# A change to a kernel

A Trainium2 kernel in raw Bass. Each change is traced through the code before it is run; then its result is given, and at the end why.

## The inputs

From the reference program:

~~~python
kernel_name = 'mk_adj_resnorm_d1_adj_r2_546442'
_drawn_inputs = setup_inputs
def setup_inputs(seed: int=0):
    np.random.seed(seed)
    _w = jnp.asarray
    def _rec_inputs():
        import jax
        import jax.numpy as jnp
        _gk = jax.random.key(seed)
        x = 7.22e-05 + 1 * jax.random.normal(jax.random.fold_in(_gk, 1), (16, 512, 256), jnp.float32)
        _w = (1.0 + jnp.arange(512, dtype=jnp.float32)) ** (-0.5)
        _w = _w / _w.mean()
        _pij = jnp.clip(0.0078125 * _w[:, None] * _w[None, :], 0.0, 1.0)
        _a = jax.random.uniform(jax.random.fold_in(_gk, 2), (512, 512)) < _pij
        _a = jnp.logical_or(_a, jnp.swapaxes(_a, -1, -2))
        _a = jnp.logical_or(_a, jnp.eye(512, dtype=bool))
        _af = _a.astype(jnp.float32)
        _af = _af * jax.random.uniform(jax.random.fold_in(_gk, 3), (512, 512), jnp.float32, 0.05, 0.00390622)
        adj = _af
        return (x, adj)
    x, adj = _rec_inputs()
    def _L0_gnn_setup():
        import jax, jax.numpy as jnp
        import numpy as np
        B, N, D, T = (64, 128, 256, 3)
        def _lin(v, W, b):
            return jnp.einsum('...i,oi->...o', v, W) + b
        key = jax.random.key(seed)
        ks = jax.random.split(key, 12)
        s2 = 1.0 / np.sqrt(2 * D)
        s1 = 1.0 / np.sqrt(D)
        return {'x': jax.random.normal(ks[0], (B, N, D), jnp.float32), 'in_mat': jax.random.uniform(ks[1], (N, N), jnp.float32) / N, 'out_mat': jax.random.uniform(ks[2], (N, N), jnp.float32) / N, 'w3_w': jax.random.normal(ks[3], (D, 2 * D), jnp.float32) * s2, 'w3_b': jnp.zeros((D,), jnp.float32), 'u3_w': jax.random.normal(ks[4], (D, D), jnp.float32) * s1, 'u3_b': jnp.zeros((D,), jnp.float32), 'w4_w': jax.random.normal(ks[5], (D, 2 * D), jnp.float32) * s2, 'w4_b': jnp.zeros((D,), jnp.float32), 'w5_w': jax.random.normal(ks[6], (D, 2 * D), jnp.float32) * s2, 'w5_b': jnp.zeros((D,), jnp.float32), 'u5_w': jax.random.normal(ks[7], (D, D), jnp.float32) * s1, 'u5_b': jnp.zeros((D,), jnp.float32)}
    _L0_gnn_all = _L0_gnn_setup()
    _L0_gnn_in = {k: v for k, v in _L0_gnn_all.items() if k in ('w3_w', 'w3_b', 'u3_w', 'u3_b', 'w4_w', 'w4_b', 'w5_w', 'w5_b', 'u5_w', 'u5_b')}
    del _L0_gnn_all
    return {'x': x, 'adj': adj, 'L0_gnn_w3_w': _L0_gnn_in['w3_w'], 'L0_gnn_w3_b': _L0_gnn_in['w3_b'], 'L0_gnn_u3_w': _L0_gnn_in['u3_w'], 'L0_gnn_u3_b': _L0_gnn_in['u3_b'], 'L0_gnn_w4_w': _L0_gnn_in['w4_w'], 'L0_gnn_w4_b': _L0_gnn_in['w4_b'], 'L0_gnn_w5_w': _L0_gnn_in['w5_w'], 'L0_gnn_w5_b': _L0_gnn_in['w5_b'], 'L0_gnn_u5_w': _L0_gnn_in['u5_w'], 'L0_gnn_u5_b': _L0_gnn_in['u5_b']}
def setup_inputs(seed=0):
    import zlib
    import numpy as np
    out = dict(_drawn_inputs(seed))
    spreads = {'L0_gnn_w3_b': (0.0, 0.46),
     'L0_gnn_u3_b': (0.0, 0.406),
     'L0_gnn_w4_b': (0.0, 0.8),
     'L0_gnn_w5_b': (0.0, 0.1),
     'L0_gnn_u5_b': (0.0, 0.1)}
    factors = {'L0_gnn_w3_w': 2.889, 'L0_gnn_w4_w': 7.03}
    for name, (base, spread) in spreads.items():
        noise = np.random.default_rng([zlib.crc32(name.encode()), seed]).standard_normal(out[name].shape)
        drawn = base * np.exp(spread * noise) if base else spread * noise
        out[name] = jnp.asarray(drawn.astype(out[name].dtype))
    for name, factor in factors.items():
        out[name] = (out[name] * factor).astype(out[name].dtype)
    return out
~~~

## The kernel

This version passes the check below. Parts that the changes do not touch are left out, as marked.

~~~python
from contextlib import ExitStack
import concourse.bass as bass
from concourse import mybir
P = 128
F32 = mybir.dt.float32
F32R = mybir.dt.float32r
ALU = mybir.AluOpType
ACT = mybir.ActivationFunctionType
STEPS = 3
EPS = 1e-5
WARM_PRODUCTS = 9
def gated_graph_resnorm(nc, B, N, D, x, x_t, adj_t, u3_t, w4_t, w3_t, w5_t, u5_t, biases, out):
    C = N // P
    K = D // P
    PAIRS = B // 2
    UNITS = 2 * STEPS
    Q = P // 32
    E = 32
    QF = C * D // Q
    assert N == 512 and K == 2 and C * D == K * N
    with ExitStack() as ctx:
        def sb(name, shape, dt=F32):
            return ctx.enter_context(nc.sbuf_tensor(name, shape, dt))
        def sem(name):
            return ctx.enter_context(nc.semaphore(name))
        ps_agg = ctx.enter_context(nc.psum_tensor("ps_agg", [P, K, N], F32))
        ps_r = ctx.enter_context(nc.psum_tensor("ps_r", [P, K, N], F32))
        ps_z = ctx.enter_context(nc.psum_tensor("ps_z", [P, K, N], F32))
        ps_v = ctx.enter_context(nc.psum_tensor("ps_v", [P, K, N], F32))
        ps_turned = [t[:, k, 0:D] for t in (ps_agg, ps_z) for k in range(K)]
        assert len(ps_turned) == C
        x_all = sb("x_all", [P, B, C * D])
        xt = sb("xt", [P, 2, K, N])
        adj_raw = x_all[:, B - 2:B, :].rearrange("p b f -> p (b f)").rearrange("p (c n) -> p c n", n=N)
        names = ["u3", "w4", "w3", "w5", "u5"]
        halves = {"u3": 1, "w4": 2, "w3": 2, "w5": 2, "u5": 1}
        w_dram = {"u3": u3_t, "w4": w4_t, "w3": w3_t, "w5": w5_t, "u5": u5_t}
        w_raw = {w: x_all[:, B - 3 - n, 0:halves[w] * K * D].rearrange("p (a k d) -> p a k d", k=K, d=D)
                 for n, w in enumerate(names)}
        bias_raw = sb("bias_raw", [P, 5, K])
        bias = sb("bias", [P, 3, K])
        identity = sb("identity", [P, P])
        adj_head, adj_rest = sb("adj_head", [P, C, N], F32R), sb("adj_rest", [P, C, N], F32R)
        w_head = {w: sb(f"{w}_head", [P, K, D], F32R) for w in names}
        w_rest = {w: sb(f"{w}_rest", [P, K, D], F32R) for w in names}
        hn_head, hn_rest = (sb(n, [P, 2, C, D], F32R) for n in ("hn_head", "hn_rest"))
        ht_head, ht_rest = (sb(n, [P, 2, K, N], F32R) for n in ("ht_head", "ht_rest"))
        a_head, a_rest = (sb(n, [P, K, N], F32R) for n in ("a_head", "a_rest"))
        rh_head, rh_rest = (sb(n, [P, K, N], F32R) for n in ("rh_head", "rh_rest"))
        ht = sb("ht", [P, 2, K, N])
        h_blocks = sb("h_blocks", [P, Q, K * C * E])
        hn = sb("hn", [P, Q, QF])
        u3h = sb("u3h", [P, K, N])
        r = sb("r", [P, K, N])
        rh = sb("rh", [P, K, N])
        z = sb("z", [P, K, N])
        v = sb("v", [P, K, N])
        stats = sb("stats", [P, 2, C, 6])
        mean_var = sb("mean_var", [P, 2, C, 2])
        var_eps = sb("var_eps", [P, 2, C])
        eps = sb("eps", [P, C])
        minus_half = sb("minus_half", [P, C])
        rstd = sb("rstd", [P, 2, C])
# ... lines 64 to 66 left out
        xt_landed = [sem("xt_even_landed"), sem("xt_odd_landed")]
        adj_landed = [sem(f"adj{c}_landed") for c in range(C)]
        w_landed = {w: sem(f"{w}_landed") for w in names}
        bias_landed = sem("bias_landed")
        out_stored = sem("out_stored")
# ... lines 72 to 75 left out
        turned = sem("turned")
# ... lines 77 to 89 left out
        z_done = sem("z_done")
        v_done = sem("v_done")
        a_head_ready = sem("a_head_ready")
        a_rest_ready = sem("a_rest_ready")
        u3_copied = sem("u3_copied")
        r_ready = sem("r_ready")
        rh_ready = sem("rh_ready")
        rh_head_ready = sem("rh_head_ready")
        rh_rest_ready = sem("rh_rest_ready")
        z_summed = sem("z_summed")
        z_ready = sem("z_ready")
        v_ready = sem("v_ready")
        v_minus_h = sem("v_minus_h")
        v_times_z = sem("v_times_z")
        h_ready = sem("h_ready")
        blocks_ready = sem("blocks_ready")
        hn_moved = sem("hn_moved")
        y_ready = sem("y_ready")
        stats_ready = sem("stats_ready")
        moments_ready = sem("moments_ready")
# ... lines 110 to 117 stand in the diff
            def load_x(pair, parity):
                sp.dma_start(x_all[:, bass.ds(2 * pair + parity, 1), :],
                             x[bass.ds(2 * pair + parity, 1), :, :].rearrange("b p f -> p b f"),
                             ).then_inc(x_landed[parity], 16)
            def load_xt(pair, parity):
                sp.dma_start(xt[:, parity, :, :],
                             xt_dram[bass.ds(2 * pair + parity, 1), :, :, :].rearrange("b p k n -> p (b k) n"),
                             ).then_inc(xt_landed[parity], 16)
            def store(pair, parity):
                sp.wait_ge(out_ready, 2 * pair + parity + 1)
                sp.dma_start(out[bass.ds(2 * pair + parity, 1), :, :].rearrange("b p f -> p b f"),
                             x_all[:, bass.ds(2 * pair + parity, 1), :],
                             ).then_inc(out_stored, 16)
            def load_next(pair):
                for parity in range(2):
                    sp.wait_ge(x_landed[parity], 16 * (pair + 1))
                    load_x(pair + 1, parity)
                    sp.wait_ge(h_ready, 2 * (UNITS * pair + parity + 1))
                    load_xt(pair + 1, parity)
            for c in range(C):
                sp.dma_start(adj_raw[:, c, :], adj_dram[:, c, :]).then_inc(adj_landed[c], 16)
                if c == 0:
                    load_x(0, 0)
            load_xt(0, 0)
            for w in names:
                sp.dma_start(w_raw[w].rearrange("p a k d -> p (a k d)"), w_dram[w]
                             ).then_inc(w_landed[w], 16)
                if w == "u3":
                    sp.dma_start(bias_raw[:, :, :].rearrange("p b k -> p (b k)"), biases
                                 ).then_inc(bias_landed, 16)
            load_x(0, 1)
            load_xt(0, 1)
            load_next(0)
            with sp.Fori(1, PAIRS - 1) as pair:
# ... lines 152 to 161 stand in the diff
            nc.gpsimd.memset(minus_half[:, :], -0.5).then_inc(constants_set, 1)
            nc.gpsimd.memset(eps[:, :], EPS).then_inc(constants_set, 1)
            pool.wait_ge(constants_set, 3)
            nc.gpsimd.affine_select(out=identity[:, :], in_=identity[:, :], compare_op=ALU.not_equal,
                                    fill=1.0, base=0, pattern=[[-1, P]], channel_multiplier=1
                                    ).then_inc(identity_ready, 1)
            def inverse_deviation(graph, parity):
                pool.wait_ge(moments_ready, graph + 1)
                nc.gpsimd.tensor_tensor(var_eps[:, parity, :], mean_var[:, parity, :, 1], eps[:, :], ALU.add
                                        ).then_inc(eps_added, 1)
# ... lines 172 to 180 stand in the diff
                nc.tensor.matmul(acc, lhs_head, rhs_head, start=first, stop=False, skip_group_check=joins)
                nc.tensor.matmul(acc, lhs_head, rhs_rest, start=False, stop=False, skip_group_check=joins)
                return nc.tensor.matmul(acc, lhs_rest, rhs_head, start=False, stop=last, skip_group_check=joins)
            def aggregate(parity, k, c, state, adjacency):
# ... lines 185 to 195 stand in the diff
                setup = very_first = first_pair and k_unit == 0
                pe.wait_ge(hn_head_ready, u + 1)
                if setup:
                    for c in range(C):
                        pe.wait_ge(adj_head_ready, c + 1)
                        for k in range(K):
                            aggregate(parity, k, c, hn_head, adj_head)
                        pe.wait_ge(adj_rest_ready, c + 1)
                        for k in range(K):
                            aggregate(parity, k, c, hn_head, adj_rest)
                for k in range(K):
                    if not setup:
                        for c in range(C):
                            aggregate(parity, k, c, hn_head, adj_head)
                            aggregate(parity, k, c, hn_head, adj_rest)
                    if k == 0:
                        pe.wait_ge(hn_rest_ready, u + 1)
                    for c in range(C):
                        last = aggregate(parity, k, c, hn_rest, adj_head)
                    last.then_inc(agg_done, 1)
                pe.wait_ge(ht_head_ready, u + 1)
                pe.wait_ge(ht_rest_ready, u + 1)
                if setup:
                    pe.wait_ge(w_head_ready, 1)
                    pe.wait_ge(w_rest_ready, 1)
                else:
                    pe.wait_ge(r_ready, 2 * u)
                for o in range(K):
                    for k in range(K):
# ... lines 225 to 230 stand in the diff
                for o in range(K):
                    pe.wait_ge(u3_copied, 2 * u + o + 1)
                    for k in range(K):
                        if o == 0:
                            pe.wait_ge(a_head_ready, 2 * u + k + 1)
                            pe.wait_ge(a_rest_ready, 2 * u + k + 1)
                        last = weigh("w4", ps_r, a_head, a_rest, k, o, last=k == K - 1, joins=True)
                    last.then_inc(r_done, 1)
# ... lines 239 to 250 stand in the diff
                else:
# ... lines 252 to 258 stand in the diff
                for o in range(K):
                    for k in range(K):
                        if o == 0:
                            pe.wait_ge(rh_head_ready, 2 * u + k + 1)
                            pe.wait_ge(rh_rest_ready, 2 * u + k + 1)
                        last = weigh("u5", ps_v, rh_head, rh_rest, k, o, last=k == K - 1)
                    last.then_inc(v_done, 1)
            pe.wait_ge(warm_ready, 1)
            for _ in range(WARM_PRODUCTS):
# ... lines 268 to 283 stand in the diff
                n = names.index(w)
                if halves[w] == 2:
                    act.wait_ge(w_summed, n)
                else:
                    act.wait_ge(w_landed[w], 16)
                nc.scalar.copy(w_head[w][:, :, :], w_raw[w][:, 0, :, :]).then_inc(w_head_ready, 1)
            def candidate(u):
                for o in range(K):
                    act.wait_ge(v_done, 2 * u - 1 + o)
                    nc.scalar.activation(v[:, o, :], ps_v[:, o, :], ACT.Tanh, bias=bias[:, 2, o:o + 1]
                                         ).then_inc(v_ready, 1)
            def aggregation_head(u, k):
                act.wait_ge(agg_done, 2 * u + k + 1)
                nc.scalar.copy(a_head[:, k, :], ps_agg[:, k, :]).then_inc(a_head_ready, 1)
# ... lines 298 to 309 stand in the diff
                very_first = isinstance(i, int) and i == 0 and k_unit == 0
                ended = k_unit in (0, UNITS - 1)
                following = not (last_pair and k_unit == UNITS - 1)
                pair = i if k_unit == 0 else i + 1
                if not very_first:
                    candidate(u)
                aggregation_head(u, 0)
                if not ended:
                    act.wait_ge(h_ready, 2 * u)
                    nc.scalar.copy(ht_head[:, other, :, :], ht[:, other, :, :]).then_inc(ht_head_ready, 1)
# ... lines 320 to 333 stand in the diff
                    act.wait_ge(r_done, 2 * u + o + 1)
                    nc.scalar.activation(r[:, o, :], ps_r[:, o, :], ACT.Sigmoid, bias=bias[:, 1, o:o + 1]
# ... lines 336 to 356 stand in the diff
                act.wait_ge(adj_landed[c], 16)
                nc.scalar.copy(adj_head[:, c, :], adj_raw[:, c, :]).then_inc(adj_head_ready, 1)
            split_x_t(0, 0)
            weight_head("u3")
            weight_head("w4")
            act.wait_ge(bias_ready, 3)
            for k_unit in range(UNITS):
                unit(0, k_unit)
            with act.Fori(1, PAIRS - 1) as i:
                for k_unit in range(UNITS):
# ... lines 367 to 373 stand in the diff
                return nc.vector.tensor_tensor(out_, whole, head.bitcast(F32), ALU.subtract)
            def aggregation_rest(u, k):
                dve.wait_ge(a_head_ready, 2 * u + k + 1)
                rest(a_rest[:, k, :], ps_agg[:, k, :], a_head[:, k, :]).then_inc(a_rest_ready, 1)
            def split_x_t(pair, parity):
                dve.wait_ge(ht_head_ready, UNITS * pair + parity + 1)
                rest(ht_rest[:, parity, :, :], xt[:, parity, :, :], ht_head[:, parity, :, :]
                     ).then_inc(ht_rest_ready, 1)
            def by_chunk(t, parity):
                return t[:, parity, :, :].rearrange("p c (f e) -> p f c e", e=E)
            def nodes_head(whole, parity):
                nc.vector.tensor_scalar(by_chunk(hn_head, parity), whole, 1.0, None, ALU.mult
                                        ).then_inc(hn_head_ready, 1)
            def nodes_rest(whole, parity, n):
                dve.wait_ge(hn_head_ready, n)
                rest(by_chunk(hn_rest, parity), whole, by_chunk(hn_head, parity)).then_inc(hn_rest_ready, 1)
            def as_rows(whole):
                return whole.rearrange("p (f c e) -> p f c e", c=C, e=E)
            def x_head(pair, parity):
                dve.wait_ge(x_landed[parity], 16 * (pair + 1))
                nodes_head(as_rows(rows(pair, parity)), parity)
            def x_rest(pair, parity):
                nodes_rest(as_rows(rows(pair, parity)), parity, UNITS * pair + parity + 1)
            def split_hn(u, parity):
                whole = as_rows(hn[:, :, :].rearrange("p q f -> p (q f)"))
                dve.wait_ge(hn_moved, u)
                nodes_head(whole, parity)
                nodes_rest(whole, parity, u + 2)
            def adjacency_rest(c):
                dve.wait_ge(adj_head_ready, c + 1)
                rest(adj_rest[:, c, :], adj_raw[:, c, :], adj_head[:, c, :]).then_inc(adj_rest_ready, 1)
            def weight_sum(w):
                dve.wait_ge(w_landed[w], 16)
                nc.vector.tensor_tensor(w_raw[w][:, 0, :, :], w_raw[w][:, 0, :, :], w_raw[w][:, 1, :, :],
                                        ALU.add).then_inc(w_summed, 1)
            def weight_rest(w):
                n = names.index(w)
                dve.wait_ge(w_head_ready, n + 1)
                rest(w_rest[w][:, :, :], w_raw[w][:, 0, :, :], w_head[w][:, :, :]).then_inc(w_rest_ready, 1)
            def less_state(u, o, h):
                dve.wait_ge(v_ready, 2 * u - 1 + o)
                nc.vector.tensor_tensor(v[:, o, :], v[:, o, :], h[:, o, :], ALU.subtract).then_inc(v_minus_h, 1)
            def times_z(u, o):
                dve.wait_ge(v_minus_h, 2 * u - 1 + o)
                dve.wait_ge(z_ready, 2 * u - 1 + o)
                nc.vector.tensor_tensor(v[:, o, :], v[:, o, :], z[:, o, :], ALU.mult).then_inc(v_times_z, 1)
            def plus_state(u, o, h, parity):
                dve.wait_ge(v_times_z, 2 * u - 1 + o)
                nc.vector.tensor_tensor(ht[:, parity, o, :], v[:, o, :], h[:, o, :], ALU.add).then_inc(h_ready, 1)
            def new_state(u, h, parity):
                less_state(u, 0, h)
                times_z(u, 0)
                less_state(u, 1, h)
                plus_state(u, 0, h, parity)
                times_z(u, 1)
                plus_state(u, 1, h, parity)
            def transpose_blocks(u, parity):
                dve.wait_ge(h_ready, 2 * u)
                nc.vector.transpose(h_blocks[:, :, :].rearrange("p j (f e) -> p j f e", e=E),
                                    ht[:, parity, :, :].rearrange("p k n -> p (k n)")
                                    .rearrange("p (f j i) -> p j f i", j=Q, i=E)).then_inc(blocks_ready, 1)
            def rows(pair, parity):
                return x_all[:, bass.ds(2 * pair + parity, 1), :].rearrange("p b f -> p (b f)")
            def chunk(y, c):
# ... lines 438 to 443 stand in the diff
                y = rows(pair, parity)
                for c in range(C):
                    last = nc.vector.bn_stats(stats[:, parity, c, :], chunk(y, c))
                last.then_inc(stats_ready, 1)
            def moments(parity):
                for c in range(C):
                    last = nc.vector.bn_aggr(mean_var[:, parity, c, :], stats[:, parity, c, :])
                last.then_inc(moments_ready, 1)
            def normalise(pair, parity):
                y = rows(pair, parity)
                dve.wait_ge(rstd_ready, 2 * pair + parity + 1)
                for c in range(C):
                    last = nc.vector.tensor_scalar(chunk(y, c), chunk(y, c), mean_var[:, parity, c, 0:1],
                                                   rstd[:, parity, c:c + 1], ALU.subtract, ALU.mult)
# ... lines 458 to 463 stand in the diff
                first_pair = isinstance(i, int) and i == 0
                very_first = first_pair and k_unit == 0
                ended = k_unit in (0, UNITS - 1)
                following = not (last_pair and k_unit == UNITS - 1)
                pair = i if k_unit == 0 else i + 1
                h_before = state((k_unit - 1) % UNITS)
                normed = k_unit < 2 and not first_pair
                if not very_first:
                    new_state(u, h_before, other)
                aggregation_rest(u, 0)
                if not very_first:
                    transpose_blocks(u, other)
                if normed:
                    dve.wait_ge(y_ready, 2 * i - 1 + k_unit)
                aggregation_rest(u, 1)
                if normed:
                    statistics(i - 1, parity)
                    dve.wait_ge(stats_ready, 2 * i - 1 + k_unit)
                if not ended:
                    dve.wait_ge(ht_head_ready, u + 2)
                    rest(ht_rest[:, other, :, :], ht[:, other, :, :], ht_head[:, other, :, :]
                         ).then_inc(ht_rest_ready, 1)
                elif following and not very_first:
                    split_x_t(pair, other)
                if very_first:
                    weight_sum("w3")
                    weight_rest("w3")
                    weight_sum("w5")
                if normed:
                    moments(parity)
                if ended and following and not very_first:
# ... lines 495 to 500 stand in the diff
                    if very_first and k == 0:
                        weight_rest("w5")
                for k in range(K):
                    dve.wait_ge(rh_head_ready, 2 * u + k + 1)
                    rest(rh_rest[:, k, :], rh[:, k, :], rh_head[:, k, :]).then_inc(rh_rest_ready, 1)
                if very_first:
                    weight_rest("u5")
                if normed:
                    normalise(i - 1, parity)
                dve.wait_ge(z_done, u + 1)
                dve.wait_ge(u3_copied, 2 * u + 2)
                nc.vector.tensor_tensor(z[:, :, :], ps_z[:, :, :], u3h[:, :, :], ALU.add).then_inc(z_summed, 1)
                if not ended:
                    split_hn(u, other)
                elif very_first:
# ... lines 516 to 518 left out
                else:
                    residual(u, i if k_unit else i - 1, other)
            nc.vector.memset(zero[:, :], 0.0).then_inc(zero_ready, 1)
            nc.vector.memset(a_head[:, 0, :].bitcast(mybir.dt.uint32), 0).then_inc(warm_ready, 1)
            adjacency_rest(0)
            x_head(0, 0)
            for c in range(1, C):
                adjacency_rest(c)
            x_rest(0, 0)
            split_x_t(0, 0)
            dve.wait_ge(bias_landed, 16)
            for n, (b, c) in enumerate(((0, 1), (2, 1), (3, 4))):
                nc.vector.tensor_tensor(bias[:, n, :], bias_raw[:, b, :], bias_raw[:, c, :], ALU.add
                                        ).then_inc(bias_ready, 1)
            weight_rest("u3")
            weight_sum("w4")
            weight_rest("w4")
            for k_unit in range(UNITS):
                unit(0, k_unit)
            with dve.Fori(1, PAIRS - 1) as i:
                for k_unit in range(UNITS):
# ... lines 540 to 563 stand in the diff
    import concourse.bacc as bacc
    from concourse.bass_utils import run_bass_kernel_spmd
    B, N, D = x.shape
    C, K, Q, E = N // P, D // P, P // 32, 32
    x, adj = np.asarray(x), np.asarray(adj)
    def weights(w):
        w = np.asarray(w)
        return np.ascontiguousarray(w.T.reshape(-1, P, D).transpose(1, 0, 2).reshape(P, -1))
    def aggregation_weights(w):
        w = np.asarray(w)
        return weights(w.reshape(D, -1, K, Q, E).transpose(0, 1, 3, 2, 4).reshape(D, -1))
    arrays = {
        "x": np.ascontiguousarray(x.reshape(B, P, C, K, Q, E).transpose(0, 1, 4, 3, 2, 5).reshape(B, P, -1)),
        "x_t": np.ascontiguousarray(x.reshape(B, P, C, D).transpose(0, 3, 2, 1).reshape(B, D, N)),
        "adj_t": np.ascontiguousarray(adj.reshape(P, C, N).transpose(2, 1, 0).reshape(N, N)),
        "u3_t": weights(L0_gnn_u3_w),
        "w4_t": aggregation_weights(L0_gnn_w4_w),
        "w3_t": aggregation_weights(L0_gnn_w3_w),
        "w5_t": aggregation_weights(L0_gnn_w5_w),
        "u5_t": weights(L0_gnn_u5_w),
        "biases": np.ascontiguousarray(
            np.stack([np.asarray(b) for b in (L0_gnn_w3_b, L0_gnn_u3_b, L0_gnn_w4_b, L0_gnn_w5_b, L0_gnn_u5_b)])
            .reshape(5, D // P, P).transpose(2, 0, 1).reshape(P, -1)),
    }
    nc = bacc.Bacc("TRN2", target_bir_lowering=False, num_devices=1)
    args = [nc.dram_tensor(f"in_{n}", a.shape, F32, kind="ExternalInput").ap() for n, a in arrays.items()]
# ... lines 590 to 594 stand in the diff
~~~

## The check

Each version is built for the chip and then run in the instruction-level simulator with its race detector on. The run must end, and the outputs must be finite and agree with the reference within bounds. A version can fail by a data race, a semaphore race, a deadlock, NaN or inf, wrong values, a read of memory that it has not written, or a refusal by the build. The simulator fills memory that was never written with NaN and refuses most reads of bytes that still belong to an earlier tile.

## Change 1, to the kernel above

~~~diff
--- before.py
+++ after.py
@@ -110,8 +110,23 @@
         eps_added = sem("eps_added")
         rstd_ready = sem("rstd_ready")
         out_ready = sem("out_ready")
+        dve_moved = sem("dve_moved")
+        last_sum_ready = sem("last_sum_ready")
+        zh_ready = sem("zh_ready")
+        kept_ready = sem("kept_ready")
+        vz_ready = sem("vz_ready")
+        last_y_ready = sem("last_y_ready")
+        last_eps_added = sem("last_eps_added")
+        last_rstd_ready = sem("last_rstd_ready")
         xt_dram = x_t.rearrange("b (k p) n -> b p k n", p=P)
         adj_dram = adj_t.rearrange("(p c) n -> p c n", c=C)
+        LAST = UNITS * PAIRS - 1
+        HALVES = 2
+        HN = N // HALVES
+        CH = C // HALVES
+        def half_cols(half):
+            return slice(half * HN, (half + 1) * HN)
+        kept = xt[:, 0, :, :]
         block = ctx.enter_context(nc.Block())
         @block.sync
         def _(sp):
@@ -152,10 +167,14 @@
                 store(pair - 1, 0)
                 store(pair - 1, 1)
                 load_next(pair)
-            for pair in (PAIRS - 2, PAIRS - 1):
-                store(pair, 0)
-                store(pair, 1)
-            sp.wait_ge(out_stored, 16 * B)
+            store(PAIRS - 2, 0)
+            store(PAIRS - 2, 1)
+            store(PAIRS - 1, 0)
+            for half in range(HALVES):
+                part = slice(half * CH * D, (half + 1) * CH * D)
+                sp.wait_ge(out_ready, B + half)
+                sp.dma_start(out[B - 1, :, part], x_all[:, B - 1, part]).then_inc(out_stored, 16)
+            sp.wait_ge(out_stored, 16 * (B - 1 + HALVES))
         @block.gpsimd
         def _(pool):
             nc.gpsimd.memset(identity[:, :], 0.0).then_inc(constants_set, 1)
@@ -172,9 +191,25 @@
                 pool.wait_ge(eps_added, graph + 1)
                 nc.gpsimd.tensor_tensor(rstd[:, parity, :], var_eps[:, parity, :], minus_half[:, :], ALU.pow
                                         ).then_inc(rstd_ready, 1)
-            with pool.Fori(0, PAIRS) as pair:
+            with pool.Fori(0, PAIRS - 1) as pair:
                 inverse_deviation(2 * pair, 0)
                 inverse_deviation(2 * pair + 1, 1)
+            pool.wait_ge(xt_landed[1], 16 * PAIRS)
+            pool.wait_ge(h_ready, 2 * (LAST - 1))
+            for k in range(K):
+                nc.gpsimd.tensor_tensor(kept[:, k, :], xt[:, 1, k, :], ht[:, 1, k, :], ALU.add).then_inc(last_sum_ready, 1)
+            for k in range(K):
+                pool.wait_ge(z_ready, 2 * LAST + k + 1)
+                nc.gpsimd.tensor_tensor(u3h[:, k, :], z[:, k, :], ht[:, 1, k, :], ALU.mult).then_inc(zh_ready, 1)
+                pool.wait_ge(last_sum_ready, k + 1)
+                pool.wait_ge(zh_ready, k + 1)
+                nc.gpsimd.tensor_tensor(kept[:, k, :], kept[:, k, :], u3h[:, k, :], ALU.subtract).then_inc(kept_ready, 1)
+            inverse_deviation(B - 2, 0)
+            for half in range(HALVES):
+                part = slice(half * CH, (half + 1) * CH)
+                pool.wait_ge(last_eps_added, half + 1)
+                nc.gpsimd.tensor_tensor(rstd[:, 1, part], var_eps[:, 1, part], minus_half[:, part], ALU.pow
+                                        ).then_inc(last_rstd_ready, 1)
         @block.tensor
         def _(pe):
             def product(acc, lhs_head, lhs_rest, rhs_head, rhs_rest, first, last=False, joins=False):
@@ -185,11 +220,33 @@
                 return nc.tensor.matmul(ps_agg[:, k, :], state[:, parity, c, k * P:(k + 1) * P], adjacency[:, c, :],
                                         start=c == 0 and state is hn_head and adjacency is adj_head,
                                         stop=c == C - 1 and state is hn_rest)
-            def weigh(w, acc, head, rest, k, o, first=False, last=False, joins=False):
+            def weigh(w, acc, head, rest, k, o, first=False, last=False, joins=False, nodes=slice(0, N)):
                 cols = slice(o * P, (o + 1) * P)
-                return product(acc[:, o, :], w_head[w][:, k, cols], w_rest[w][:, k, cols],
-                               head[:, k, :], rest[:, k, :], first, last, joins)
-            def unit(i, k_unit):
+                return product(acc[:, o, nodes], w_head[w][:, k, cols], w_rest[w][:, k, cols],
+                               head[:, k, nodes], rest[:, k, nodes], first, last, joins)
+            def update_gate(u, parts):
+                if not (isinstance(u, int) and u == 0):
+                    pe.wait_ge(z_summed, u)
+                for o in range(K):
+                    for k in range(K):
+                        if parts == K and o == 0:
+                            pe.wait_ge(a_head_ready, 2 * u + k + 1)
+                            pe.wait_ge(a_rest_ready, 2 * u + k + 1)
+                        last = weigh("w3", ps_z, a_head, a_rest, k, o, first=k == 0, last=k == K - 1)
+                    if o >= K - parts:
+                        last.then_inc(z_done, 1)
+            def last_candidate(u):
+                for half in range(HALVES):
+                    for k in range(K):
+                        if half == 0:
+                            pe.wait_ge(rh_head_ready, 2 * u + k + 1)
+                            pe.wait_ge(rh_rest_ready, 2 * u + k + 1)
+                        for o in range(K):
+                            last = weigh("u5", ps_v, rh_head, rh_rest, k, o, last=k == K - 1, joins=True,
+                                         nodes=half_cols(half))
+                            if k == K - 1:
+                                last.then_inc(v_done, 1)
+            def unit(i, k_unit, final=False):
                 u = UNITS * i + k_unit
                 parity = k_unit % 2
                 first_pair = isinstance(i, int) and i == 0
@@ -225,6 +282,8 @@
                         last = weigh("u3", ps_r, ht_head[:, parity], ht_rest[:, parity], k, o,
                                      first=k == 0, last=k == K - 1)
                     last.then_inc(u3_done, 1)
+                if final:
+                    update_gate(u, K)
                 if setup:
                     pe.wait_ge(w_head_ready, 2)
                     pe.wait_ge(w_rest_ready, 2)
@@ -239,12 +298,8 @@
                 if setup:
                     pe.wait_ge(w_head_ready, 3)
                     pe.wait_ge(w_rest_ready, 3)
-                else:
-                    pe.wait_ge(z_summed, u)
-                for o in range(K):
-                    for k in range(K):
-                        last = weigh("w3", ps_z, a_head, a_rest, k, o, first=k == 0, last=k == K - 1)
-                last.then_inc(z_done, 1)
+                if not final:
+                    update_gate(u, 1)
                 if setup:
                     pe.wait_ge(w_head_ready, 4)
                     pe.wait_ge(w_rest_ready, 4)
@@ -252,7 +307,10 @@
                     pe.wait_ge(v_ready, 2 * u)
                 for o in range(K):
                     for k in range(K):
-                        weigh("w5", ps_v, a_head, a_rest, k, o, first=k == 0)
+                        weigh("w5", ps_v, a_head, a_rest, k, o, first=k == 0, joins=final)
+                if final:
+                    last_candidate(u)
+                    return
                 if setup:
                     pe.wait_ge(w_head_ready, 5)
                     pe.wait_ge(w_rest_ready, 5)
@@ -268,16 +326,18 @@
                 nc.tensor.matmul(ps_v[:, 0, :], a_head[:, 0, 0:P], a_head[:, 0, :], start=True, stop=True)
             for k_unit in range(UNITS):
                 unit(0, k_unit)
-            with pe.Fori(1, PAIRS) as i:
+            with pe.Fori(1, PAIRS - 1) as i:
                 for k_unit in range(UNITS):
                     unit(i, k_unit)
+            for k_unit in range(UNITS):
+                unit(PAIRS - 1, k_unit, final=k_unit == UNITS - 1)
             pe.wait_ge(identity_ready, 1)
-            pe.wait_ge(h_ready, 2 * UNITS * PAIRS)
             for c in range(C):
                 for k in range(K):
-                    last = nc.tensor.transpose(ps_turned[c][:, k * P:(k + 1) * P], ht[:, 1, k, c * P:(c + 1) * P],
-                                               identity[:, :])
-                last.then_inc(turned, 1)
+                    if c % CH == 0:
+                        pe.wait_ge(last_y_ready, K * (c // CH) + k + 1)
+                    nc.tensor.transpose(ps_turned[c][:, k * P:(k + 1) * P], v[:, k, c * P:(c + 1) * P],
+                                        identity[:, :]).then_inc(turned, 1)
         @block.scalar
         def _(act):
             def weight_head(w):
@@ -298,12 +358,18 @@
             def split_x_t(pair, parity):
                 act.wait_ge(xt_landed[parity], 16 * (pair + 1))
                 nc.scalar.copy(ht_head[:, parity, :, :], xt[:, parity, :, :]).then_inc(ht_head_ready, 1)
-            def move(n, count):
+            def move(n, count, last=False):
                 for m in range(n, n + count):
                     q, j = m // Q, m % Q
-                    last = nc.scalar.copy(hn[E * j:E * (j + 1), q, :], h_blocks[E * q:E * (q + 1), j, :])
-                if n + count == Q * Q:
-                    last.then_inc(hn_moved, 1)
+                    moved = nc.scalar.copy(hn[E * j:E * (j + 1), q, :], h_blocks[E * q:E * (q + 1), j, :])
+                if last:
+                    moved.then_inc(hn_moved, 1)
+            def gate(u, parts):
+                for o in range(K):
+                    if o < parts:
+                        act.wait_ge(z_summed, u + o + 1)
+                    nc.scalar.activation(z[:, o, :], z[:, o, :], ACT.Sigmoid, bias=bias[:, 0, o:o + 1]
+                                         ).then_inc(z_ready, 1)
             def unit(i, k_unit, last_pair=False):
                 u = UNITS * i + k_unit
                 other = 1 - k_unit % 2
@@ -320,14 +386,19 @@
                 elif following and not very_first:
                     split_x_t(pair, other)
                 aggregation_head(u, 1)
+                final = last_pair and k_unit == UNITS - 1
                 if not very_first:
                     act.wait_ge(blocks_ready, u)
                     move(0, 2)
                 for o in range(K):
                     act.wait_ge(u3_done, 2 * u + o + 1)
                     nc.scalar.copy(u3h[:, o, :], ps_r[:, o, :]).then_inc(u3_copied, 1)
-                    if not very_first:
+                    if final:
+                        move(2 + 2 * o, 2, last=o == K - 1)
+                    elif not very_first:
                         move(2 + 3 * o, 3)
+                if final:
+                    gate(u, 2)
                 if very_first:
                     weight_head("w3")
                 for o in range(K):
@@ -336,21 +407,20 @@
                                          ).then_inc(r_ready, 1)
                     if very_first and o == 0:
                         weight_head("w5")
-                    elif o == 0:
+                    elif o == 0 and not final:
                         move(8, 2)
                 for k in range(K):
                     act.wait_ge(rh_ready, 2 * u + k + 1)
                     nc.scalar.copy(rh_head[:, k, :], rh[:, k, :]).then_inc(rh_head_ready, 1)
                 if very_first:
                     weight_head("u5")
+                if final:
+                    return
                 if not very_first:
-                    move(10, 6)
+                    move(10, 6, last=True)
                 else:
                     split_x_t(pair, other)
-                act.wait_ge(z_summed, u + 1)
-                for o in range(K):
-                    nc.scalar.activation(z[:, o, :], z[:, o, :], ACT.Sigmoid, bias=bias[:, 0, o:o + 1]
-                                         ).then_inc(z_ready, 1)
+                gate(u, 1)
             act.wait_ge(zero_ready, 1)
             nc.scalar.activation(table_use[:, :], zero[:, :], ACT.Sigmoid)
             for c in range(C):
@@ -367,7 +437,11 @@
                     unit(i, k_unit)
             for k_unit in range(UNITS):
                 unit(PAIRS - 1, k_unit, last_pair=True)
-            candidate(UNITS * PAIRS)
+            for half in range(HALVES):
+                for o in range(K):
+                    act.wait_ge(v_done, 2 * LAST + K * half + o + 1)
+                    nc.scalar.activation(v[:, o, half_cols(half)], ps_v[:, o, half_cols(half)], ACT.Tanh,
+                                         bias=bias[:, 2, o:o + 1]).then_inc(v_ready, 1)
         @block.vector
         def _(dve):
             def rest(out_, whole, head):
@@ -438,6 +512,8 @@
                 return y.rearrange("p (f c e) -> p f c e", c=C, e=E)[:, :, c, :]
             def residual(u, pair, parity):
                 y = rows(pair, parity)
+                if isinstance(u, int) and u == LAST:
+                    dve.wait_ge(dve_moved, 1)
                 dve.wait_ge(hn_moved, u)
                 nc.vector.tensor_tensor(y, hn[:, :, :].rearrange("p q f -> p (q f)"), y, ALU.add).then_inc(y_ready, 1)
             def statistics(pair, parity):
@@ -458,6 +534,70 @@
                 last.then_inc(out_ready, 1)
             def state(k_unit):
                 return xt[:, k_unit % 2, :, :] if k_unit < 2 else ht[:, k_unit % 2, :, :]
+            def gate_sum(u, o):
+                dve.wait_ge(z_done, u + o + 1)
+                dve.wait_ge(u3_copied, 2 * u + o + 1)
+                nc.vector.tensor_tensor(z[:, o, :], ps_z[:, o, :], u3h[:, o, :], ALU.add).then_inc(z_summed, 1)
+            def reset_state(u, k, h):
+                dve.wait_ge(r_ready, 2 * u + k + 1)
+                nc.vector.tensor_tensor(rh[:, k, :], r[:, k, :], h[:, k, :], ALU.mult).then_inc(rh_ready, 1)
+            def reset_rest(u, k):
+                dve.wait_ge(rh_head_ready, 2 * u + k + 1)
+                rest(rh_rest[:, k, :], rh[:, k, :], rh_head[:, k, :]).then_inc(rh_rest_ready, 1)
+            def finish(u, h):
+                for m in range(6, Q * Q):
+                    q, j = m // Q, m % Q
+                    last = nc.vector.tensor_copy(hn[E * j:E * (j + 1), q, :], h_blocks[E * q:E * (q + 1), j, :])
+                last.then_inc(dve_moved, 1)
+                gate_sum(u, 0)
+                residual(u, PAIRS - 1, 0)
+                gate_sum(u, 1)
+                dve.wait_ge(y_ready, B - 1)
+                statistics(PAIRS - 1, 0)
+                reset_state(u, 0, h)
+                dve.wait_ge(stats_ready, B - 1)
+                moments(0)
+                reset_state(u, 1, h)
+                reset_rest(u, 0)
+                reset_rest(u, 1)
+                normalise(PAIRS - 1, 0)
+                for half in range(HALVES):
+                    last_state(half)
+                for half in range(HALVES):
+                    last_moments(half)
+                for half in range(HALVES):
+                    last_normalise(half)
+            def last_state(half):
+                cols = half_cols(half)
+                for k in range(K):
+                    dve.wait_ge(v_ready, 2 * LAST + K * half + k + 1)
+                    nc.vector.tensor_tensor(v[:, k, cols], v[:, k, cols], z[:, k, cols], ALU.mult).then_inc(vz_ready, 1)
+                for k in range(K):
+                    if half == 0:
+                        dve.wait_ge(kept_ready, k + 1)
+                    dve.wait_ge(vz_ready, K * half + k + 1)
+                    nc.vector.tensor_tensor(v[:, k, cols], v[:, k, cols], kept[:, k, cols], ALU.add
+                                            ).then_inc(last_y_ready, 1)
+            def last_moments(half):
+                part = slice(half * CH, (half + 1) * CH)
+                for c in range(half * CH, (half + 1) * CH):
+                    dve.wait_ge(turned, K * (c + 1))
+                    last = nc.vector.bn_stats(stats[:, 1, c, :], ps_turned[c])
+                last.then_inc(stats_ready, 1)
+                dve.wait_ge(stats_ready, B - 1 + half + 1)
+                for c in range(half * CH, (half + 1) * CH):
+                    last = nc.vector.bn_aggr(mean_var[:, 1, c, :], stats[:, 1, c, :])
+                last.then_inc(moments_ready, 1)
+                dve.wait_ge(moments_ready, B - 1 + half + 1)
+                nc.vector.tensor_scalar(var_eps[:, 1, part], mean_var[:, 1, part, 1], EPS, None, ALU.add
+                                        ).then_inc(last_eps_added, 1)
+            def last_normalise(half):
+                dve.wait_ge(last_rstd_ready, half + 1)
+                for c in range(half * CH, (half + 1) * CH):
+                    last = nc.vector.tensor_scalar(x_all[:, B - 1, c * D:(c + 1) * D], ps_turned[c],
+                                                   mean_var[:, 1, c, 0:1], rstd[:, 1, c:c + 1],
+                                                   ALU.subtract, ALU.mult)
+                last.then_inc(out_ready, 1)
             def unit(i, k_unit, last_pair=False):
                 u = UNITS * i + k_unit
                 parity, other = k_unit % 2, 1 - k_unit % 2
@@ -495,6 +635,9 @@
                     x_head(pair, other)
                     x_rest(pair, other)
                 h = state(k_unit)
+                if last_pair and k_unit == UNITS - 1:
+                    finish(u, h)
+                    return
                 for k in range(K):
                     dve.wait_ge(r_ready, 2 * u + k + 1)
                     nc.vector.tensor_tensor(rh[:, k, :], r[:, k, :], h[:, k, :], ALU.mult).then_inc(rh_ready, 1)
@@ -540,24 +683,6 @@
                     unit(i, k_unit)
             for k_unit in range(UNITS):
                 unit(PAIRS - 1, k_unit, last_pair=True)
-            units = UNITS * PAIRS
-            dve.wait_ge(y_ready, B - 1)
-            statistics(PAIRS - 1, 0)
-            new_state(units, state(UNITS - 1), 1)
-            dve.wait_ge(stats_ready, B - 1)
-            moments(0)
-            y = rows(PAIRS - 1, 1)
-            for c in range(C):
-                dve.wait_ge(turned, c + 1)
-                by_quadrant = [t.rearrange(how, q=Q, k=K) for t, how in (
-                    (ps_turned[c], "p (k q e) -> p q k e"), (chunk(y, c), "p (q k) e -> p q k e"))]
-                nc.vector.tensor_tensor(by_quadrant[1], by_quadrant[0], by_quadrant[1], ALU.add).then_inc(y_ready, 1)
-            dve.wait_ge(y_ready, B - 1 + C)
-            statistics(PAIRS - 1, 1)
-            dve.wait_ge(stats_ready, B)
-            moments(1)
-            normalise(PAIRS - 1, 0)
-            normalise(PAIRS - 1, 1)
 def kernel(x, adj, L0_gnn_w3_w, L0_gnn_w3_b, L0_gnn_u3_w, L0_gnn_u3_b, L0_gnn_w4_w, L0_gnn_w4_b,
            L0_gnn_w5_w, L0_gnn_w5_b, L0_gnn_u5_w, L0_gnn_u5_b):
     import numpy as np
@@ -590,5 +715,6 @@
     args.append(nc.dram_tensor("out", (B, P, C * D), F32, kind="ExternalOutput").ap())
     gated_graph_resnorm(nc, B, N, D, *args)
     result = run_bass_kernel_spmd(nc, [{f"in_{n}": a for n, a in arrays.items()}], core_ids=[0])
-    out = result.results[0]["out"].reshape(B, P, Q, K, C, E)
-    return np.ascontiguousarray(out.transpose(0, 1, 4, 3, 2, 5).reshape(B, N, D))
+    raw = result.results[0]["out"]
+    out = raw.reshape(B, P, Q, K, C, E).transpose(0, 1, 4, 3, 2, 5).reshape(B, N, D)
+    return np.ascontiguousarray(np.concatenate([out[:B - 1], raw[B - 1:].reshape(1, N, D)]))
~~~

### Trace

1. The hunks in order, with B=16, PAIRS=8, UNITS=6, C=4, K=2, N=512, LAST=47.
 - Setup: eight semaphores, `LAST`, `HALVES`, `HN`=256, `CH`=2, and `kept` as a view of `xt[:, 0]`.
 - sync: graph 15 is stored in two halves.
 - gpsimd: the loop stops at pair 6. Then come `kept`, `u3h` reused for z*h, graph 14's deviation, and half-wise `pow` for graph 15.
 - tensor: `weigh` takes `nodes`. New `update_gate` and `last_candidate` appear, the last pair is unrolled, and transposes read `v`.
 - scalar: `move(..., last)`, `gate`, a final unit with only six moves, and a tail tanh by halves of `ps_v`.
 - vector: `residual` waits `dve_moved`. `finish`, `last_state`, `last_moments` and `last_normalise` are new, and the old tail is removed.
 - host: the last graph is taken in plain row layout.

2. Sync counts. `out_ready` gets 14 increments for graphs 0..13, 15 from `normalise(PAIRS - 1, 0)`, then 16 and 17 from `last_normalise`. The waits are 15, `B + half` = 16 and 17. `out_stored` ends at 15 full stores plus 2 halves, which is 16*17, as waited. This closes.

3. Does gpsimd overwrite live bytes in `xt[:, 0]`? Its gate is `pool.wait_ge(h_ready, 2 * (LAST - 1))` = 92, which `plus_state` reaches in unit 46. Graph 14's x^T was last read as a state by `less_state` in unit 43, earlier on vector. Scalar's split of it was observed by vector through `ht_head_ready`. `ht[:, 1]`, written in unit 46, is complete at 92 and no later write touches it, because the old tail `new_state` is gone. `xt[:, 1]` is covered by `xt_landed[1]` at 128. This closes.

4. Is `u3h` overwritten before the gate sum reads it? Gpsimd waits `z_ready` at 95+k. Scalar gives 95 only after `z_summed` 48, which follows vector's read of `u3h[:, 0]`, and gives 96 after 49. `z_done` gets 48 and 49 from `update_gate(u, K)`, since `o >= K - parts` holds for both values of o. Each pool read-after-write has its wait (`last_sum_ready`, `zh_ready`). The algebra is x+h-zh+zv, as required.

5. Deadlock check of unit 47. Tensor issues u3, then w3, needing only the `a_*` splits and `z_summed` 47. Scalar copies `u3h`, performs moves 0..5, increments `hn_moved` to 47, then waits `z_summed` 48 and 49. Vector's `finish` gives 48, waits `hn_moved` 47 in `residual`, and gives 49. Then r, rh and the candidate proceed. Gpsimd reaches `inverse_deviation(B - 2, 0)` after `z_ready` 96, and `moments_ready` 15 comes from vector. No cycle appears.

6. The moves taken over by vector. `finish` begins with:
 `last = nc.vector.tensor_copy(hn[E * j:E * (j + 1), q, :], h_blocks[E * q:E * (q + 1), j, :])`
 for m=6..15. Scalar's moves are m=0..5, so the destinations are disjoint. The old readers of `hn` are `split_hn` of unit 46. Its `hn_rest_ready` 48 is waited by tensor before `agg_done` 96, then `a_head_ready` 96, then vector. The write-after-read closes.

7. Who orders the read of `h_blocks`? The writer is vector's own `transpose_blocks(47, 0)`, which increments `blocks_ready` to 47. Vector's sequence afterwards is `aggregation_rest(47, 1)`, with its wait `a_head_ready` ≥ 96. The branches for `normed`, `not ended` and `following` are then all skipped for k_unit=5, and `finish` starts. No `dve.wait_ge(blocks_ready, ...)` stands there. Could `a_head_ready` 96 carry it? Scalar issues `aggregation_head(u, 1)` before `act.wait_ge(blocks_ready, u)`, and tensor's `agg_done` depends on adjacency products of `hn_*`. So no chain carries it. The first move reads bytes of the transpose with no semaphore between them.

8. Is queue order enough? The Trainium skill, on VectorE's DRAIN, says a read after a write on that engine is not made safe by the drain and wants a semaphore. It also reports that one intervening vector op removed the stale read on the chip. `aggregation_rest(47, 1)` is such an op, so silicon may well read right data; it is still no recorded ordering. The surrounding code puts a wait even past an intervening op: `plus_state(u, 0, ...)` waits `v_times_z` with `less_state(u, 1, h)` in between, and `transpose_blocks` waits `h_ready` past `aggregation_rest(u, 0)`. This access is unordered by semaphore and is a finding.

9. `dve_moved` and `hn_moved` both precede `residual`, so the read of `hn` closes. `y_ready` 15, `stats_ready` 15 and `moments_ready` 15 match their producers.

10. The split candidate. `ps_v` is `[P, K, N]` fp32, so `ps_v[:, o, :]` is 512*4 = 2048 bytes, exactly one bank. `last_candidate` for half 0 issues k=0 (o=0,1), then k=1 (o=0 gives `v_done` 95, o=1 gives 96). It then goes straight to half 1, writing `ps_v[:, 0, 256:512]` and `ps_v[:, 1, 256:512]`, with increments 97 and 98. No wait stands before half 1, since the `rh_*` waits are under `if half == 0`.

11. Scalar's tail waits `v_done` ≥ 95 and reads `ps_v[:, 0, 0:256]` for the tanh, then at 96 reads `ps_v[:, 1, 0:256]`. Are the columns separate? Yes, so no byte overlaps. Are the banks separate? No: tensor's half 1 products write bank o over all 128 partitions during that window. The Trainium skill's PSUM page states that a TensorE write and a ScalarE read of one bank × quadrant raise `PSUM_COLLISION` even at disjoint columns, and that they must be guarded by bank. Nothing holds tensor back until `v_ready`. This is a second unordered pair.

12. Accumulation flags there: w5 with `first=k == 0` clears and writes the full bank o, and u5 accumulates on its half without start. The bits stay set for half 1, so the values would be right. `joins=final` skips the group check.

13. Final transposes. `ps_turned[0..3]` are four separate banks. Tensor waits `last_y_ready` 1,2 for c=0 and 3,4 for c=2, matching `last_state`. `turned` is waited at `K * (c + 1)`, so both k blocks of chunk c are in before `bn_stats`. Tensor writing chunk 1 while vector reads chunk 0 uses different banks. `ps_agg` and `ps_z` were drained before through `a_rest_ready` and `z_summed`.

14. Tail statistics: `stats_ready` 16, 17 and `moments_ready` 16, 17 are waited after each production. `last_eps_added` gates the pool `pow`, and `last_rstd_ready` gates the normalise. Vector inputs from PSUM are one tensor each, which is legal. For the host layout, column c*128+p of x^T is node p*4+c, so `raw` reshaped gives `(N, D)` directly. This closes.

15. Ranking: the earliest fault is vector's unguarded read of `h_blocks` in `finish`, present whatever the timing. After it comes the same-bank overlap of tensor's half 1 with scalar's half 0 tanh. Counts, values and progress hold otherwise. Both faults are of the unordered-access kind, so the forecast is a data race. The remaining doubt is whether the detector accepts same-queue order with an op in between and works by bytes rather than banks.

Verdict before the run: it fails with a data race (chance of passing: 23 in 100).

### Result

The version failed with a data race.

~~~text
RaceCondition: Single-core race (core 0)
READ(h_blocks) without proper synchronization with prior op WRITE(h_blocks) which is DVE instruction #1002, but this READ is only synchronized with DVE instructions through #1000.
Prior Instruction I-3886 : DVE StreamTranspose wait:S[h_ready]>=94 out=[dt.float32@h_blocks_set:[[1024, 128], [1, 1024]]] in=[dt.float32@ht_set:[[2048, 128], [32, 4], [128, 8], [1, 32]]]  update:S[blocks_ready]++1
Current Instruction I-3889 : DVE TensorCopy out=[dt.float32@hn_set+65792:[[1024, 32], [1, 256]]] in=[dt.float32@h_blocks_set+33280:[[1024, 32], [1, 256]]] 
~~~

## Trying a fix

Step 7 found it: the StreamTranspose is `transpose_blocks(47, 0)`, after the wait `h_ready` 94; the TensorCopy is the first in `finish`, m=6, synchronized only through #1000, not #1002. The repair awaits `blocks_ready` there. Step 11's equally missing order on `ps_v` gets a per-bank wait.

~~~diff
--- before.py
+++ after.py
@@ -243,4 +243,6 @@
                             pe.wait_ge(rh_rest_ready, 2 * u + k + 1)
                         for o in range(K):
+                            if half > 0 and k == 0:
+                                pe.wait_ge(v_ready, 2 * u + K * (half - 1) + o + 1)
                             last = weigh("u5", ps_v, rh_head, rh_rest, k, o, last=k == K - 1, joins=True,
                                          nodes=half_cols(half))
@@ -546,4 +548,5 @@
                 rest(rh_rest[:, k, :], rh[:, k, :], rh_head[:, k, :]).then_inc(rh_rest_ready, 1)
             def finish(u, h):
+                dve.wait_ge(blocks_ready, u)
                 for m in range(6, Q * Q):
                     q, j = m // Q, m % Q
~~~

Units 1 to 47 each raise `blocks_ready` once, so the wait for 47 covers the transpose and all ten copies. Tensor's second half waits for `v_ready` 95 and 96, which scalar gives after `v_done` 95 and 96, already issued in the first half; no cycle forms. The remaining risk is a second race in the long tail, or a refusal of the half-bank accumulation; the recounted waits make that the lesser likelihood. Chance of passing: 80 in 100.

The patched version passed the check.

The run confirms that no race on `h_blocks` is reported with `blocks_ready` awaited; the patched version was not run on a chip. That wait cures the reported fault. No run tested the `v_ready` waits alone, so they are not proven by the result. They keep the split by halves, but give up the overlap of tensor's half 1 products in bank o with scalar's half 0 tanh on that bank.

## Why change 1 failed

The deciding rule is the checker's, from the message: queue order on vector is not synchronization. Before the change all sixteen moves ran on scalar behind `act.wait_ge(blocks_ready, u)`, which protected them.

On a chip this pair is probably harmless (not run). The Trainium skill's VectorE page measured one intervening op removing the stale read, and its held-instruction model makes the first copy wait.

The trace in hindsight. The forecast was right. Step 7 decided it, and step 8 rightly treated the intervening op as no recorded order. One detail of step 3 is false: the last read of graph 14's x^T as a state is by `plus_state(u, 1, h, parity)` in unit 43, which adds `h[:, o, :]` after `less_state` has run. The step's conclusion stands, because that read also precedes `h_ready` 92.

The result settles part of step 15's doubt: the detector does not accept vector's queue order with an op in between. Whether it judges by bank stays open, since the failing run stopped at `h_blocks` and the patched version no longer has the overlap of steps 10 and 11.

To carry over. When copies move from one engine to the engine that produced their source, check that the consumer's wait on the producer's semaphore moves too, because this checker does not accept vector queue order. When a PSUM result is drained by halves, check that the half still being written lies in another bank or another 32-partition quadrant, or that a semaphore keeps its writes and the drain apart.
